# A change to a kernel

A Trainium2 kernel in raw Bass. Each change is traced through the code before it is run; then its result is given, and at the end why.

## The inputs

The reference program's inputs, by name, type and shape:

~~~text
x: float32 [8, 256, 512]
ctx_2048: float32 [8, 256, 512]
L0_xattn_Wq: float32 [512, 512]
L0_xattn_bq: float32 [512]
L0_xattn_Wkv: float32 [512, 1024]
L0_xattn_bkv: float32 [1024]
L0_xattn_Wp: float32 [512, 512]
L0_xattn_bp: float32 [512]
L0_ffn_w_gating: float32 [2, 512, 2048]
L0_ffn_w_linear: float32 [2048, 512]
~~~

## The kernel

This version passes the check below. Parts that the changes do not touch are left out, as marked.

~~~python
import concourse.bass as bass
from concourse import mybir
from contextlib import ExitStack
import math
FP32 = mybir.dt.float32
BF16 = mybir.dt.bfloat16
FP16 = mybir.dt.float16
FP8 = mybir.dt.float8e4
U8 = mybir.dt.uint8
U16 = mybir.dt.uint16
ALU = mybir.AluOpType
ACT = mybir.ActivationFunctionType
AX_X = mybir.AxisListType.X
P = 128
T = 2048
D = 512
H = 16
HD = D // H
NT = T // P
DC = D // P
# ... lines 21 to 29 left out
ROUND = 12582912.0
LN255 = math.log(255.0)
SCALE = float(1.0 / math.sqrt(HD))
# ... lines 33 to 35 left out
def wait(eng, sem, value):
    if isinstance(value, int) and value <= 0:
        return
    eng.wait_ge(sem, value)
def carry(eng, passed):
    eng.sem_inc(passed, 1)
def projections(nc, x2, c2, A_Wq, A_bq, A_Wkv, A_bkv, keep):
    k3T, vint, vsum, vscale, qint, stats, ident, identb = keep
    ctx = ExitStack()
    with ctx:
        sb = lambda name, shape, dt: ctx.enter_context(nc.sbuf_tensor(name, shape, dt))
        pb = lambda name: ctx.enter_context(nc.psum_tensor(name, [P, BANK], FP32))
        sem = lambda name: ctx.enter_context(nc.semaphore(name))
        Wkv = sb("Wkv", [P, DC, 2 * D], FP32)
        Wq = sb("Wq", [P, DC, D], FP32)
        ctx_in = sb("ctx_in", [P, 2, D], FP32)
        x_in = sb("x_in", [P, 2, D], FP32)
        ctxT = sb("ctxT", [P, 2, DC, P], FP32)
        xT = sb("xT", [P, 2, DC, P], FP32)
        bk = sb("bk", [P, D], FP32)
        bv = sb("bv", [P, D], FP32)
        bq = sb("bq", [P, D], FP32)
        kf = sb("kf", [P, H, HD], FP32)
# ... lines 59 to 64 stand in the diff
        std = sb("std", [P, 1], FP32)
        rstd = sb("rstd", [P, 1], FP32)
        kmax = sb("kmax", [P, H], FP32)
        kscale = sb("kscale", [P, H], FP32)
        krecip = sb("krecip", [P, H], FP32)
        qmax = sb("qmax", [P, H], FP32)
        qscale = sb("qscale", [P, H], FP32)
        qrecip = sb("qrecip", [P, H], FP32)
        vm4 = sb("vm4", [P, DC], FP32)
        vr4 = sb("vr4", [P, DC], FP32)
        vdiag = sb("vdiag", [P, DC, P], FP32)
        ones = sb("ones", [P, P], FP32)
        ps_ctxT = pb("ps_ctxT")
        ps_xT = pb("ps_xT")
        ps_k, ps_v, ps_q = pb("ps_k"), pb("ps_v"), pb("ps_q")
        ps_kT = [ctx.enter_context(nc.psum_tensor(f"ps_kT{i}", [P, HB, P], BF16)) for i in range(2)]
        k_cols = k3T[:, :, :].rearrange("p h (c r e) -> p h c r e", r=P, e=2)
        s_wkv, s_wq, s_bias = sem("wkv_in"), sem("wq_in"), sem("biases_in")
        s_ctx = [sem(f"ctx_in{i}") for i in range(2)]
# ... lines 84 to 86 left out
        s_k_ps, s_v_ps, s_q_ps = sem("k_in_psum"), sem("v_in_psum"), sem("q_in_psum")
        s_bn, s_mv, s_rstd, s_xn = sem("bn_done"), sem("mean_var"), sem("rstd_done"), sem("x_normalised")
        s_var, s_std = sem("variance_eps"), sem("std_done")
        s_kf, s_kmax, s_kscale, s_krecip = sem("k_biased"), sem("k_max"), sem("k_scale"), sem("k_recip")
        s_kdiv, s_kround, s_kval = sem("k_divided"), sem("k_rounded"), sem("k_value")
        s_khi, s_krest, s_kmid, s_klo = sem("k_hi"), sem("k_rest"), sem("k_mid"), sem("k_lo")
        s_kT_ps, s_k3T = sem("k_transposed_in_psum"), sem("k_transposed")
        s_vf, s_vmax = sem("v_biased"), sem("v_max")
        s_qf, s_qmax, s_qscale, s_qrecip = sem("q_biased"), sem("q_max"), sem("q_scale"), sem("q_recip")
        s_qdiv, s_qint = sem("q_divided"), sem("q_rounded")
# ... lines 97 to 101 left out
        s_stat, s_qkept, s_passed = sem("q_stats"), sem("q_scale_kept"), sem("passed")
        with nc.Block() as block:
            @block.sync
            def _(sp):
# ... lines 106 to 110 left out
                with sp.Fori(0, NT // 2 - 1) as i:
                    for p in range(2):
# ... lines 113 to 115 left out
                        sp.dma_start(ctx_in[:, p, :], c2[bass.ds((n + 2) * P, P), :]).then_inc(s_ctx[p], 16)
                        sp.wait_ge(s_xT_ps, n + 1)
                        carry(sp, s_passed)
                        sp.dma_start(x_in[:, p, :], x2[bass.ds((n + 2) * P, P), :]).then_inc(s_x[p], 16)
                for p in range(2):
                    sp.wait_ge(s_ctx[p], 16 * (NT // 2))
                    sp.wait_ge(s_x[p], 16 * (NT // 2))
            @block.gpsimd
            def _(pool):
                nc.gpsimd.memset(ident[:, :], 0.0).then_inc(s_ident0, 1)
                pool.wait_ge(s_ident0, 1)
                nc.gpsimd.affine_select(out=ident[:, :], in_=ident[:, :], compare_op=ALU.not_equal, fill=1.0,
                                        base=0, pattern=[[-1, P]], channel_multiplier=1).then_inc(s_ident, 1)
                pool.wait_ge(s_ident, 1)
                nc.gpsimd.tensor_copy(identb[:, :], ident[:, :]).then_inc(s_identb, 1)
                nc.gpsimd.memset(ones[:, :], 1.0).then_inc(s_ones, 1)
            @block.scalar
            def _(act):
                act.dma_start(Wkv[:, :, :], A_Wkv.rearrange("(c p) n -> p c n", p=P)).then_inc(s_wkv, 16)
# ... lines 135 to 147 stand in the diff
                    act.wait_ge(s_ctxT_ps, n + 1)
                    wait(act, s_v_ps, n - 1)
                    nc.scalar.copy(ctxT[:, p, :, :], ps_ctxT[:, :].rearrange("p (c t) -> p c t", c=DC)).then_inc(s_ctxT, 1)
# ... lines 151 to 169 stand in the diff
                pe.wait_ge(s_identb, 1)
                def k_transposes(n, p):
                    pe.wait_ge(s_klo, n + 1)
                    for b in range(2):
                        wait(pe, s_k3T, n * 2 - 1 + b)
                        for h in range(HB):
                            last = nc.tensor.transpose(ps_kT[b][0:PARTS * HD, h, :],
                                                       krep[:, p, b * HB + h, :, :].rearrange("t a d -> t (a d)"), identb[:, :])
                        last.then_inc(s_kT_ps, 1)
                def q_product(n, p):
                    pe.wait_ge(s_xT, n + 1)
                    wait(pe, s_qf, n)
                    for c in range(DC):
                        last = nc.tensor.matmul(ps_q[:, :], xT[:, p, c, :], Wq[:, c, :],
                                                start=(c == 0), stop=(c == DC - 1))
                    last.then_inc(s_q_ps, 1)
                def body(i, n, p):
                    pe.wait_ge(s_ctx[p], 16 * (i + 1))
                    wait(pe, s_ctxT, n)
                    for c in range(DC):
                        last = nc.tensor.transpose(ps_ctxT[:, c * P:(c + 1) * P], ctx_in[:, p, c * P:(c + 1) * P], ident[:, :])
                    last.then_inc(s_ctxT_ps, 1)
                    pe.wait_ge(s_xn, n + 1)
                    wait(pe, s_xT, n)
                    for c in range(DC):
                        last = nc.tensor.transpose(ps_xT[:, c * P:(c + 1) * P], x_in[:, p, c * P:(c + 1) * P], ident[:, :])
                    last.then_inc(s_xT_ps, 1)
# ... lines 197 to 205 stand in the diff
                        last = nc.tensor.matmul(ps_k[:, :], ctxT[:, p, c, :], Wkv[:, c, 0:D],
                                                start=(c == 0), stop=(c == DC - 1))
                    last.then_inc(s_k_ps, 1)
                    wait(pe, s_vf, n)
                    for c in range(DC):
# ... lines 211 to 224 stand in the diff
                pe.wait_ge(s_vdiag, DC)
                pe.wait_ge(s_ones, 1)
                for c in range(DC):
                    last = nc.tensor.matmul(ps_xT[:, c * P:(c + 1) * P], ones[:, :], vdiag[:, c, :], start=True, stop=True)
                last.then_inc(s_vrow, 1)
            @block.vector
            def _(dve):
# ... lines 232 to 259 stand in the diff
                    carry(dve, s_passed)
# ... lines 261 to 283 stand in the diff
                    nc.vector.tensor_tensor(kf[:, :, :], kf[:, :, :], krecip[:, :].unsqueeze(2).broadcast_to([P, H, HD]),
                                            ALU.mult).then_inc(s_kdiv, 1)
                    dve.wait_ge(s_kdiv, n + 1)
                    nc.vector.tensor_scalar(kflat, kflat, ROUND, -ROUND, ALU.add, ALU.add).then_inc(s_kround, 1)
# ... lines 288 to 309 stand in the diff
                dve.wait_ge(s_stat, 2)
                nc.vector.tensor_scalar(stats[:, 0:NT, 1, :], stats[:, 0:NT, 0, :], -1.0, None, ALU.mult).then_inc(s_stat, 1)
                dve.wait_ge(s_vmT, 1)
                nc.vector.tensor_reduce(vm4[:, :], ps_ctxT[:, :].rearrange("p (c t) -> p c t", c=DC),
                                        axis=AX_X, op=ALU.max).then_inc(s_vm4, 1)
                dve.wait_ge(s_vm4, 1)
                nc.vector.tensor_scalar(vscale[:, :], vm4[:, :], 1.0 / 127.0, 1e-8, ALU.mult, ALU.max).then_inc(s_vs, 1)
                dve.wait_ge(s_vs, 1)
                nc.vector.reciprocal(vr4[:, :], vscale[:, :]).then_inc(s_vr, 1)
                dve.wait_ge(s_vr, 1)
                for c in range(DC):
                    nc.vector.tensor_scalar(vdiag[:, c, :], ident[:, :], vr4[:, c:c + 1], None, ALU.mult).then_inc(s_vdiag, 1)
                dve.wait_ge(s_vrow, 1)
                nc.vector.tensor_tensor(Vf[:, :, :], Vf[:, :, :], ps_xT[:, :].unsqueeze(1).broadcast_to([P, NT, D]),
                                        ALU.mult).then_inc(s_vdiv, 1)
                dve.wait_ge(s_vdiv, 1)
                nc.vector.tensor_scalar(vint[:, :, :], Vf[:, :, :], ROUND, -ROUND, ALU.add, ALU.add).then_inc(s_vint, 1)
                dve.wait_ge(s_vint, 1)
                v4 = vint[:, :, :].rearrange("p (b a) d -> p b a d", a=4)
                nc.vector.tensor_tensor(vsum[:, :, :], v4[:, :, 0, :], v4[:, :, 1, :], ALU.add).then_inc(s_vpair, 1)
                dve.wait_ge(s_vpair, 1)
                nc.vector.tensor_tensor(vsum[:, :, :], vsum[:, :, :], v4[:, :, 2, :], ALU.add).then_inc(s_vpair, 1)
                dve.wait_ge(s_vpair, 2)
                nc.vector.tensor_tensor(vsum[:, :, :], vsum[:, :, :], v4[:, :, 3, :], ALU.add).then_inc(s_vsum, 1)
                dve.wait_ge(s_vsum, 1)
def attention(nc, x2, A_Wp, A_bp, A_wg, A_wl, x1_d, wg_d, wl_d, keep, x1_mv):
    k3T, vint, vsum, vscale, qint, stats, ident, identb = keep
    WG = 2 * D * F // P // NT
    WL = F * D // P // NT
# ... lines 339 to 344 left out
    with ctx:
        sb = lambda name, shape, dt: ctx.enter_context(nc.sbuf_tensor(name, shape, dt))
        sem = lambda name: ctx.enter_context(nc.semaphore(name))
        prob = sb("prob", [P, PBUF, T], U8)
        probT = sb("probT", [P, 2, NT, GROUP, P], FP16)
        qrep = sb("qrep", [P, H, PARTS, HD], BF16)
        q3T = sb("q3T", [P, H, P], BF16)
        Wp = sb("Wp", [P, DC, D], FP32)
        bp = sb("bp", [P, D], FP32)
        xres = sb("xres", [P, D], FP32)
        x1 = sb("x1", [P, D], FP32)
        attn = sb("attn", [P, DC, P], FP32)
        attnT = sb("attnT", [P, DC, P], FP32)
        rsum = sb("rsum", [P, H, HD], FP32)
# ... lines 359 to 397 left out
        def tile_loop(eng, body):
            body(0, True)
            with eng.Fori(1, NT) as t:
                body(t, False)
        with nc.Block() as block:
            @block.sync
            def _(sp):
                sp.dma_start(Wp[:, :, :], A_Wp.rearrange("(c p) n -> p c n", p=P)).then_inc(s_Wp, 16)
                sp.dma_start(bp[:, :], A_bp.partition_broadcast(P)).then_inc(s_bp, 16)
                def body(t, first):
                    if not first:
                        sp.wait_ge(s_x1, t)
                        carry(sp, s_passed)
                    sp.dma_start(xres[:, :], x2[bass.ds(t * P, P), :]).then_inc(s_xres, 16)
                tile_loop(sp, body)
            @block.gpsimd
            def _(pool):
                nc.gpsimd.memset(minus[:, :], -1024.0).then_inc(s_const, 1)
                def q_repeat(t):
                    src = qint[:, bass.ds(t * D, D)].rearrange("p (h d) -> p h d", h=H)
                    nc.gpsimd.tensor_copy(qrep[:, :, :, :], src.unsqueeze(2).broadcast_to([P, H, PARTS, HD])).then_inc(s_qrep, 1)
                q_repeat(0)
                pool.wait_ge(s_bp, 16)
                def spread(t):
                    pool.wait_ge(s_rtotal, t * NG + NG)
                    carry(pool, s_passed)
                    nc.gpsimd.tensor_copy(rsum[:, :, :], rtotal[:, :].unsqueeze(2).broadcast_to([P, H, HD])).then_inc(s_rsum, 1)
                    pool.wait_ge(s_xres, 16 * (t + 1))
                    nc.gpsimd.tensor_tensor(xres[:, :], xres[:, :], bp[:, :], ALU.add).then_inc(s_xb, 1)
                def store(t):
                    pool.wait_ge(s_x1, t + 1)
                    pool.dma_start(x1_d[bass.ds(t * P, P), :], x1[:, :]).then_inc(s_x1out, 16)
                    pool.wait_ge(s_x1out, (t + 1) * 16)
                def body(t, first):
                    wait(pool, s_wsum, t)
                    pool.dma_start(w_in[:, 0:WG], wg_flat[bass.ds(t, 1), :, :].rearrange("a p c -> p (a c)")).then_inc(s_win, 16)
                    pool.dma_start(w_in[:, WG:WC], wl_flat[bass.ds(t, 1), :, :].rearrange("a p c -> p (a c)")).then_inc(s_win, 16)
                    pool.wait_ge(s_qT, t * 2 + 2)
                    carry(pool, s_passed)
                    q_repeat(t + 1)
                    if not first:
                        spread(t - 1)
                    pool.wait_ge(s_win, t * 32 + 32)
                    carry(pool, s_passed)
                    nc.gpsimd.tensor_scalar(w_sig[:, :], w_in[:, :], E4M3_SHIFT, 0.0, ALU.mult, ALU.max).then_inc(s_wabs, 1)
                    nc.gpsimd.tensor_scalar(w_neg[:, :], w_in[:, :], -E4M3_SHIFT, 0.0, ALU.mult, ALU.max).then_inc(s_wabs, 1)
                    pool.wait_ge(s_wabs, t * 3 + 2)
                    nc.gpsimd.tensor_tensor(w_sig[:, :], w_sig[:, :], w_neg[:, :], ALU.add).then_inc(s_wabs, 1)
                    pool.wait_ge(s_wabs, t * 3 + 3)
                    carry(pool, s_passed)
                    nc.gpsimd.tensor_scalar(w_sig[:, :], w_sig[:, :], E4M3_LEAST, None, ALU.max).then_inc(s_wsig, 1)
                    pool.wait_ge(s_wsig, t + 1)
                    nc.gpsimd.tensor_tensor(w_in[:, :], w_in[:, :], w_sig[:, :], ALU.add).then_inc(s_wsum, 1)
                    pool.wait_ge(s_wsum, t + 1)
                    wait(pool, s_wout, t * 32)
                    nc.gpsimd.tensor_tensor(w_out[:, :], w_in[:, :], w_sig[:, :], ALU.subtract).then_inc(s_wr, 1)
                    pool.wait_ge(s_wr, t + 1)
                    pool.dma_start(wgd_flat[bass.ds(t, 1), :, :].rearrange("a p c -> p (a c)"), w_out[:, 0:WG]).then_inc(s_wout, 16)
                    pool.dma_start(wld_flat[bass.ds(t, 1), :, :].rearrange("a p c -> p (a c)"), w_out[:, WG:WC]).then_inc(s_wout, 16)
                    if not first:
                        store(t - 1)
                tile_loop(pool, body)
# ... lines 460 to 464 left out
            def _(pe):
                def pv_part(t, g, c):
# ... lines 467 to 470 left out
                    for kb in range(4 * c, 4 * c + 4):
                        for j in range(GROUP):
                            last = nc.tensor.matmul(pm[j * HD:(j + 1) * HD, 0:P],
                                                    vint[:, kb, g * P + j * HD:g * P + (j + 1) * HD],
# ... lines 475 to 493 left out
                def q_transposes(t, b):
                    pe.wait_ge(s_qrep, t + 1)
                    for h in range(HB):
                        last = nc.tensor.transpose(pq[0:PARTS * HD, h, :],
                                                   qrep[:, b * HB + h, :, :].rearrange("t a d -> t (a d)"), identb[:, :])
                    last.then_inc(s_qT, 1)
                def prob_transposes(t, h):
                    pe.wait_ge(s_exp, t * (2 * H) + 2 * (h + 1))
                    wait(pe, s_probT, t * H + h)
# ... lines 503 to 505 left out
                def jobs(h, t, first):
                    if h == 0:
                        if not first:
                            pe.wait_ge(s_attn, t * NG - 1)
                        q_transposes(t, 1)
                    if not first:
# ... lines 512 to 523 left out
                    for g, at in ((0, 6), (1, 10), (2, 14)):
                        if h in (at, at + 1):
                            if h == at and g == 0:
                                if first:
# ... lines 528 to 530 left out
                            if h == at and g == 1:
                                if first:
# ... lines 533 to 542 left out
                def scores(t, h, half, first):
                    if h % HB == 0 and half == 0:
                        pe.wait_ge(s_q3T, t * 2 + h // HB + 1)
                    if half == 0:
                        slot = 0
                        wait(pe, s_copy, t * H + h)
                    else:
                        slot = 1 + h % 2
                        wait(pe, s_exp, t * (2 * H) + 2 * (h - 1))
                    for u in range(2):
                        last = nc.tensor.matmul(ps[:, slot, u * BANK:(u + 1) * BANK], q3T[0:PARTS * HD, h, :],
                                                k3T[0:PARTS * HD, h, half * HALF + u * BANK:half * HALF + (u + 1) * BANK],
                                                start=True, stop=True)
                    last.then_inc(s_scores, 1)
                def body(t, first):
                    scores(t, 0, 0, first)
                    for h in range(H):
                        scores(t, h, 1, first)
                        if h >= 2:
                            prob_transposes(t, h - 2)
                        elif not first:
                            prob_transposes(t - 1, H + h - 2)
                        if h < H - 1:
                            scores(t, h + 1, 0, first)
                        jobs(h, t, first)
# ... lines 568 to 570 left out
                tile_loop(pe, body)
# ... lines 572 to 581 left out
            def _(dve):
                def totals(t, g):
                    hs = slice(g * GROUP, (g + 1) * GROUP)
                    dve.wait_ge(s_exp, t * (2 * H) + 2 * GROUP * (g + 1))
                    if g == 0:
                        wait(dve, s_rsum, t)
                    nc.vector.tensor_tensor(total[:, hs], halves[:, hs, 0], halves[:, hs, 1], ALU.add).then_inc(s_total, 1)
                    dve.wait_ge(s_total, t * NG + g + 1)
                    nc.vector.reciprocal(rtotal[:, hs], total[:, hs]).then_inc(s_rtotal, 1)
                def split_words(t, h):
                    g, j = h // GROUP, h % GROUP
                    dve.wait_ge(s_pT, t * H + h + 1)
                    wait(dve, s_pv, t * NG + g - 1)
# ... lines 595 to 599 left out
                def q_columns(t, b):
                    dve.wait_ge(s_qT, t * 2 + b + 1)
                    nc.vector.tensor_copy(q3T[0:PARTS * HD, b * HB:(b + 1) * HB, :], pq[0:PARTS * HD, :, :]).then_inc(s_q3T, 1)
                def scaled(t, g):
                    dve.wait_ge(s_pv, t * NG + g + 1)
                    if g == 0:
                        wait(dve, s_attnT, t)
                    nc.vector.tensor_scalar(attn[:, g, :], pm[:, 0:P], vscale[:, g:g + 1], None, ALU.mult).then_inc(s_attn, 1)
                def normalise(t):
                    dve.wait_ge(s_R, t + 1)
                    nc.vector.tensor_tensor(attnT[:, :, :], attn[:, :, :], pm[:, :].rearrange("p (c t) -> p c t", c=DC),
                                            ALU.mult).then_inc(s_attnT, 1)
                def residual(t):
                    dve.wait_ge(s_proj, t + 1)
                    dve.wait_ge(s_xb, t + 1)
                    nc.vector.tensor_tensor(x1[:, :], pm[:, :], xres[:, :], ALU.add).then_inc(s_x1, 1)
                    dve.wait_ge(s_x1, t + 1)
                    nc.vector.bn_stats(bn[:, :], x1[:, :]).then_inc(s_bn, 1)
                def moments(t):
                    dve.wait_ge(s_bn, t + 1)
                    carry(dve, s_passed)
                    nc.vector.bn_aggr(mv[:, :], bn[:, :]).then_inc(s_mv, 1)
                    dve.wait_ge(s_mv, t + 1)
                    nc.vector.tensor_copy(x1_mv[:, bass.ds(t, 1), :].rearrange("p a m -> p (a m)"), mv[:, :]).then_inc(s_kept, 1)
                def body(t, first):
                    wait(dve, s_bias, t * H)
                    nc.vector.tensor_copy(qs_dve[:, :, :], stats[:, bass.ds(t, 1), 1:3, :].rearrange("p a s h -> p (a s) h")).then_inc(s_qsd, 1)
                    for h in range(H):
                        dve.wait_ge(s_copy, t * H + h + 1)
                        dve.wait_ge(s_scores, t * (2 * H) + 2 * h + 2)
                        wait(dve, s_bias, t * H + h)
# ... lines 631 to 635 left out
                        wait(dve, s_exp, t * (2 * H) + 2 * (h - 3))
                        nc.vector.tensor_scalar(bias[:, h % 4:h % 4 + 1], running[:, HALF - 1:HALF], qs_dve[:, 1, h:h + 1],
                                                qs_dve[:, 0, h:h + 1], ALU.add, ALU.mult).then_inc(s_bias, 1)
                        if h >= 2:
                            split_words(t, h - 2)
                        elif not first:
# ... lines 642 to 648 left out
                        if not first:
# ... lines 650 to 653 left out
                            if h == 5:
                                normalise(t - 1)
                            if h == 9:
                                residual(t - 1)
                            if h == 10:
                                moments(t - 1)
# ... lines 660 to 662 left out
                tile_loop(dve, body)
# ... lines 664 to 668 left out
                normalise(last)
                residual(last)
                moments(last)
                dve.wait_ge(s_kept, NT)
            @block.scalar
            def _(act):
                def copy_scores(t, h):
                    act.wait_ge(s_scores, t * (2 * H) + 2 * h + 1)
                    wait(act, s_exp, t * (2 * H) + 2 * (h - 2) + 1)
                    nc.scalar.copy(copies[:, h % 2, :], ps[:, 0, :]).then_inc(s_copy, 1)
                def exps(t, h):
                    act.wait_ge(s_bias, t * H + h + 1)
                    wait(act, s_pT, t * H + h - PBUF + 1)
                    if h % GROUP == 0:
                        wait(act, s_total, (t - 1) * NG + h // GROUP + 1)
# ... lines 684 to 690 left out
                def body(t, first):
                    for h in range(H):
                        copy_scores(t, h)
                        if h > 0:
                            exps(t, h - 1)
                        else:
                            if not first:
                                exps(t - 1, H - 1)
                            wait(act, s_exp, t * (2 * H))
                            nc.scalar.copy(qs_act[:, :], stats[:, bass.ds(t, 1), 0, :].rearrange("p a h -> p (a h)")).then_inc(s_qsa, 1)
                            act.wait_ge(s_qsa, t + 1)
                tile_loop(act, body)
                exps(NT - 1, H - 1)
def ffn(nc, x1_d, wg_d, wl_d, out2, x1_mv, identb):
# ... lines 705 to 711 left out
    with ctx:
        sb = lambda name, shape, dt: ctx.enter_context(nc.sbuf_tensor(name, shape, dt))
        pb = lambda name: ctx.enter_context(nc.psum_tensor(name, [P, BANK], FP32))
        sem = lambda name: ctx.enter_context(nc.semaphore(name))
        wg = sb("wg", [P, 2, DC, F], BF16)
        wl = sb("wl", [P, HT, D], BF16)
        yT = sb("yT", [P, DC, T], BF16)
        x1 = sb("x1c", [P, NT, D], FP32)
        std = sb("std2", [P, NT], FP32)
        rstd = sb("rstd2", [P, NT], FP32)
        y8 = sb("y8", [P, 2, D], FP8)
        y16 = sb("y16", [P, 2, D], BF16)
# ... lines 724 to 730 left out
        ob = sb("ob", [P, TT, D], BF16)
        of = sb("of", [P, TT, D], FP32)
# ... lines 733 to 735 left out
        y_ps = [ps_o[i][:, 0:D // 2].bitcast(BF16).rearrange("p (c t) -> p c t", c=DC) for i in range(TT)]
# ... lines 737 to 746 left out
        with nc.Block() as block:
# ... lines 748 to 760 left out
            def _(act):
# ... lines 762 to 770 left out
                for t in range(NT):
                    act.wait_ge(s_yT_ps, t + 1)
                    nc.scalar.copy(yT[:, :, t * P:(t + 1) * P], y_ps[t % 4]).then_inc(s_yT, 1)
                def body(c, first):
                    for h in range(HT):
                        n = c * HT + h
                        b = h % 2
                        act.wait_ge(s_g, n + 1)
                        wait(act, s_gelu, n - 1)
                        nc.scalar.copy(gate[:, b, :], ps_g[b][:, :]).then_inc(s_gate, 1)
                        act.wait_ge(s_gate, n + 1)
                        wait(act, s_prod, n - 1)
                        nc.scalar.activation(gelu[:, b, :], gate[:, b, :], ACT.Gelu_apprx_tanh).then_inc(s_gelu, 1)
                    for a in range(TT):
                        act.wait_ge(s_o, c * TT + a + 1)
                        wait(act, s_of, (c - 1) * TT + a + 1)
                        nc.scalar.copy(ob[:, a, :], ps_o[a][:, :]).then_inc(s_ob, 1)
                body(0, True)
                with act.Fori(1, NC) as c:
                    body(c, False)
            @block.vector
            def _(dve):
                nc.vector.tensor_scalar(x1_mv[:, :, 1], x1_mv[:, :, 1], EPS, None, ALU.add).then_inc(s_var, 1)
                dve.wait_ge(s_std, 1)
                nc.vector.reciprocal(rstd[:, :], std[:, :]).then_inc(s_rstd, 1)
                dve.wait_ge(s_rstd, 1)
                for t in range(NT):
                    if t % TT == 0:
                        dve.wait_ge(s_x1[t // TT], 16)
                    wait(dve, s_y16, t - 1)
                    nc.vector.tensor_scalar(y8[:, t % 2, :], x1[:, t, :], x1_mv[:, t, 0:1], rstd[:, t:t + 1],
                                            ALU.subtract, ALU.mult, saturate=False).then_inc(s_y8, 1)
                    dve.wait_ge(s_y8, t + 1)
                    wait(dve, s_yT_ps, t - 1)
                    nc.vector.tensor_copy(y16[:, t % 2, :], y8[:, t % 2, :]).then_inc(s_y16, 1)
                def body(c, first, par=None):
                    for h in range(HT):
                        n = c * HT + h
                        b = h % 2
                        dve.wait_ge(s_u, n + 1)
                        nc.vector.tensor_copy(up[:, b, :], ps_u[b][:, :]).then_inc(s_up, 1)
                        dve.wait_ge(s_up, n + 1)
                        dve.wait_ge(s_gelu, n + 1)
                        nc.vector.tensor_tensor(act_b[:, b, :], gelu[:, b, :], up[:, b, :], ALU.mult).then_inc(s_prod, 1)
                        dve.wait_ge(s_prod, n + 1)
                        wait(dve, s_hid, n - 1)
                        nc.vector.tensor_scalar(sig[:, b, :], act_b[:, b, :], -E4M3_SHIFT, E4M3_LEAST,
                                                ALU.mult, ALU.max).then_inc(s_sig, 1)
                        dve.wait_ge(s_sig, 2 * n + 1)
                        nc.vector.scalar_tensor_tensor(out=sig[:, b, :], in0=act_b[:, b, :], scalar=E4M3_SHIFT,
                                                       in1=sig[:, b, :], op0=ALU.mult, op1=ALU.max).then_inc(s_sig, 1)
                        dve.wait_ge(s_sig, 2 * n + 2)
                        nc.vector.tensor_tensor(summed[:, b, :], act_b[:, b, :], sig[:, b, :], ALU.add).then_inc(s_sum, 1)
                    for a in range(TT):
                        dve.wait_ge(s_ob, c * TT + a + 1)
                        if a == 0:
                            wait(dve, s_store, c * 16)
                        nc.vector.tensor_tensor(of[:, a, :], ob[:, a, :], x1[:, c * TT + a, :], ALU.add).then_inc(s_of, 1)
                for c in range(NC):
                    body(c, c == 0, c % 2)
            @block.gpsimd
            def _(pool):
                def body(c, first):
                    for h in range(HT):
                        n = c * HT + h
                        pool.wait_ge(s_sum, n + 1)
                        wait(pool, s_lin, n - 3)
                        nc.gpsimd.tensor_tensor(hid[:, h % 4, :], summed[:, h % 2, :], sig[:, h % 2, :], ALU.subtract).then_inc(s_hid, 1)
                body(0, True)
                for c in range(1, NC):
                    body(c, False)
            @block.tensor
            def _(pe):
                def linear(c, h):
                    pe.wait_ge(s_hid, c * HT + h + 1)
                    for a in range(TT):
                        if h == 0:
                            wait(pe, s_ob, (c - 1) * TT + a + 1)
# ... lines 849 to 857 left out
                def body(c, first):
                    for h in range(HT):
                        n = c * HT + h
                        b = h % 2
                        if h % 2 == 0 and c == 0:
                            pe.wait_ge(s_w[h // 2], 48)
                        if h == 0:
                            pe.wait_ge(s_yT, TT * (c + 1))
                        wait(pe, s_gate, n - 1)
                        for k in range(DC):
                            last = nc.tensor.matmul(ps_g[b][:, :], wg[:, 0, k, h * P:(h + 1) * P],
                                                    yT[:, k, c * TC:(c + 1) * TC], start=(k == 0), stop=(k == DC - 1))
                        last.then_inc(s_g, 1)
                        wait(pe, s_up, n - 1)
                        for k in range(DC):
                            last = nc.tensor.matmul(ps_u[b][:, :], wg[:, 1, k, h * P:(h + 1) * P],
                                                    yT[:, k, c * TC:(c + 1) * TC], start=(k == 0), stop=(k == DC - 1))
                        last.then_inc(s_u, 1)
                        if h >= LAG:
                            linear(c, h - LAG)
                    for h in range(HT - LAG, HT):
                        linear(c, h)
                for t in range(NT):
                    pe.wait_ge(s_y16, t + 1)
                    wait(pe, s_yT, t - 3)
# ... lines 883 to 885 left out
                for c in range(NC):
                    body(c, c == 0)
def build(nc, A_x, A_ctx, A_Wq, A_bq, A_Wkv, A_bkv, A_Wp, A_bp, A_wg, A_wl, out):
# ... lines 889 to 891 left out
    x1_d = nc.dram_tensor("x1_scratch", (T, D), FP32, kind="Internal").ap()
    wg_d = nc.dram_tensor("wg_scratch", (2, D, F), BF16, kind="Internal").ap()
    wl_d = nc.dram_tensor("wl_scratch", (F, D), BF16, kind="Internal").ap()
    with nc.sbuf_tensor("x1_mv", [P, NT, 2], FP32) as x1_mv, nc.sbuf_tensor("identb", [P, P], BF16) as identb:
      ctx = ExitStack()
      with ctx:
        sb = lambda name, shape, dt: ctx.enter_context(nc.sbuf_tensor(name, shape, dt))
        keep = (
            sb("k3T", [P, H, T], BF16),
            sb("vint", [P, NT, D], FP16),
            sb("vsum", [P, NT // 4, D], FP16),
            sb("vscale", [P, DC], FP32),
            sb("qint", [P, (NT + 1) * D], BF16),
            sb("stats", [P, NT, 3, H], FP32),
# ... lines 906 to 909 left out
        with nc.Block() as block:
            @block.vector
            def _(dve):
                nc.vector.memset(keep[4][:, NT * D:], 0.0).then_inc(s_pad, 1)
# ... lines 914 to 934 left out
~~~

## The check

Each version is built for the chip and then run in the instruction-level simulator with its race detector on. The run must end, and the outputs must be finite and agree with the reference within bounds. A version can fail by a data race, a semaphore race, a deadlock, NaN or inf, wrong values, a read of memory that it has not written, or a refusal by the build. The simulator fills memory that was never written with NaN and refuses most reads of bytes that still belong to an earlier tile. The race detector takes semaphore waits and drains, with what follows from them, as order. Queue order serves between TensorE's matmuls and transposes, except in the row-tile case below; on another engine it does not order a compute instruction's write after an earlier compute instruction's read, whatever the distance. It also counts as data races, when nothing orders them, two engines on one PSUM bank and 32-partition quadrant, reads included; two matmuls from different row tiles of one tiling mode into one bank and quadrant; and two Pool instructions in which different Q7 cores both read or both write the same 16 partitions, the cores being counted from each operand's start partition. A wait on an engine's compute instruction covers its earlier compute instructions. Most reads of SBUF or PSUM bytes last written under another tensor's name are refused, padding included.

## Change 1, to the kernel above

~~~diff
--- before.py
+++ after.py
@@ -59,6 +59,7 @@
         qf = sb("qf", [P, H, HD], FP32)
         Vf = sb("Vf", [P, NT, D], FP32)
         vmax = sb("vmax", [P, D], FP32)
+        vpair = sb("vpair", [P, D], FP32)
         krep = sb("krep", [P, 2, H, PARTS, HD], BF16)
         bn = sb("bn", [P, 6], FP32)
         mv = sb("mv", [P, 2], FP32)
@@ -135,13 +136,19 @@
                 act.dma_start(bk[:, :], A_bkv[0:D].partition_broadcast(P)).then_inc(s_bias, 16)
                 act.dma_start(bv[:, :], A_bkv[D:2 * D].partition_broadcast(P)).then_inc(s_bias, 16)
                 act.dma_start(bq[:, :], A_bq.partition_broadcast(P)).then_inc(s_bias, 16)
-                def k_columns(i, n, p):
-                    c = i if p == 0 else i - 1
+                def k_columns(c, n, p):
                     for b in range(2):
                         act.wait_ge(s_kT_ps, n * 2 + b + 1)
                         out = k_cols[0:PARTS * HD, b * HB:(b + 1) * HB, bass.ds(c, 1), :, p]
                         nc.scalar.copy(out.rearrange("p h c r -> p h (c r)"), ps_kT[b][0:PARTS * HD, :, :]).then_inc(s_k3T, 1)
+                def k_parts(n, p):
+                    act.wait_ge(s_kval, n + 1)
+                    wait(act, s_kT_ps, (n - 1) * 2)
+                    nc.scalar.copy(krep[:, p, :, 0, :], kf[:, :, :]).then_inc(s_khi, 1)
+                    act.wait_ge(s_krest, n + 1)
+                    nc.scalar.copy(krep[:, p, :, 1, :], kf[:, :, :]).then_inc(s_kmid, 1)
                 def body(i, n, p):
+                    started = not isinstance(n, int)
                     act.wait_ge(s_var, n + 1)
                     wait(act, s_rstd, n)
                     nc.scalar.activation(std[:, :], mv[:, 1:2], ACT.Sqrt).then_inc(s_std, 1)
@@ -151,19 +158,18 @@
                     act.wait_ge(s_xT_ps, n + 1)
                     wait(act, s_q_ps, n - 1)
                     nc.scalar.copy(xT[:, p, :, :], ps_xT[:, :].rearrange("p (c t) -> p c t", c=DC)).then_inc(s_xT, 1)
-                    if not (isinstance(n, int) and n == 0):
-                        k_columns(i, n - 1, 1 - p)
-                    act.wait_ge(s_kval, n + 1)
-                    wait(act, s_kT_ps, (n - 1) * 2)
-                    nc.scalar.copy(krep[:, p, :, 0, :], kf[:, :, :]).then_inc(s_khi, 1)
-                    act.wait_ge(s_krest, n + 1)
-                    nc.scalar.copy(krep[:, p, :, 1, :], kf[:, :, :]).then_inc(s_kmid, 1)
+                    if started:
+                        k_columns(i - 1, n - 2, p)
+                    if started or n > 0:
+                        k_parts(n - 1, 1 - p)
                 for p in range(2):
                     body(0, p, p)
                 with act.Fori(1, NT // 2) as i:
                     for p in range(2):
                         body(i, i * 2 + p, p)
-                k_columns(NT // 2, NT - 1, 1)
+                k_columns(NT // 2 - 1, NT - 2, 0)
+                k_parts(NT - 1, 1)
+                k_columns(NT // 2 - 1, NT - 1, 1)
             @block.tensor
             def _(pe):
                 pe.wait_ge(s_ident, 1)
@@ -197,9 +203,6 @@
                     if isinstance(n, int) and n == 0:
                         pe.wait_ge(s_wq, 16)
                         pe.wait_ge(s_wkv, 16)
-                    else:
-                        q_product(n - 1, 1 - p)
-                        k_transposes(n - 1, 1 - p)
                     pe.wait_ge(s_ctxT, n + 1)
                     wait(pe, s_kf, n)
                     for c in range(DC):
@@ -211,14 +214,16 @@
                         last = nc.tensor.matmul(ps_v[:, :], ctxT[:, p, c, :], Wkv[:, c, D:2 * D],
                                                 start=(c == 0), stop=(c == DC - 1))
                     last.then_inc(s_v_ps, 1)
+                    q_product(n, p)
+                    if not (isinstance(n, int) and n == 0):
+                        k_transposes(n - 1, 1 - p)
                 for p in range(2):
                     body(0, p, p)
                 with pe.Fori(1, NT // 2) as i:
                     for p in range(2):
                         body(i, i * 2 + p, p)
-                q_product(NT - 1, 1)
                 k_transposes(NT - 1, 1)
-                pe.wait_ge(s_vmax, 1)
+                pe.wait_ge(s_vmax, NT + 1)
                 for c in range(DC):
                     last = nc.tensor.transpose(ps_ctxT[:, c * P:(c + 1) * P], vmax[:, c * P:(c + 1) * P], ident[:, :])
                 last.then_inc(s_vmT, 1)
@@ -232,28 +237,10 @@
                 dve.wait_ge(s_bias, 48)
                 nc.vector.tensor_scalar(bq[:, :], bq[:, :], SCALE, None, ALU.mult).then_inc(s_bq, 1)
                 dve.wait_ge(s_bq, 1)
-                def q_quantise(n, p):
-                    qflat = qf[:, :, :].rearrange("p h d -> p (h d)")
-                    dve.wait_ge(s_q_ps, n + 1)
-                    nc.vector.scalar_tensor_tensor(out=qflat, in0=ps_q[:, :], scalar=SCALE, in1=bq[:, :],
-                                                   op0=ALU.mult, op1=ALU.add).then_inc(s_qf, 1)
-                    dve.wait_ge(s_qf, n + 1)
-                    nc.vector.tensor_reduce(qmax[:, :], qf[:, :, :], axis=AX_X, op=ALU.max,
-                                            apply_absolute_value=True).then_inc(s_qmax, 1)
-                    dve.wait_ge(s_qmax, n + 1)
-                    nc.vector.tensor_scalar(qscale[:, :], qmax[:, :], 1.0 / 127.0, 1e-8, ALU.mult, ALU.max).then_inc(s_qscale, 1)
-                    dve.wait_ge(s_qscale, n + 1)
-                    nc.vector.reciprocal(qrecip[:, :], qscale[:, :]).then_inc(s_qrecip, 1)
-                    nc.vector.tensor_copy(stats[:, bass.ds(n, 1), 0, :].rearrange("p a h -> p (a h)"), qscale[:, :]).then_inc(s_qkept, 1)
-                    dve.wait_ge(s_qrecip, n + 1)
-                    nc.vector.tensor_tensor(qf[:, :, :], qf[:, :, :], qrecip[:, :].unsqueeze(2).broadcast_to([P, H, HD]),
-                                            ALU.mult).then_inc(s_qdiv, 1)
-                    dve.wait_ge(s_qdiv, n + 1)
-                    nc.vector.tensor_scalar(qint[:, bass.ds(n * D, D)], qflat, ROUND, -ROUND,
-                                            ALU.add, ALU.add).then_inc(s_qint, 1)
-                    dve.wait_ge(s_qint, n + 1)
-                    dve.wait_ge(s_qkept, n + 1)
-                def body(i, n, p):
+                nc.vector.memset(vmax[:, :], 0.0).then_inc(s_vmax, 1)
+                kflat = kf[:, :, :].rearrange("p h d -> p (h d)")
+                qflat = qf[:, :, :].rearrange("p h d -> p (h d)")
+                def moments(i, n, p):
                     dve.wait_ge(s_x[p], 16 * (i + 1))
                     nc.vector.bn_stats(bn[:, :], x_in[:, p, :]).then_inc(s_bn, 1)
                     dve.wait_ge(s_bn, n + 1)
@@ -261,23 +248,28 @@
                     nc.vector.bn_aggr(mv[:, :], bn[:, :]).then_inc(s_mv, 1)
                     dve.wait_ge(s_mv, n + 1)
                     nc.vector.tensor_scalar(mv[:, 1:2], mv[:, 1:2], EPS, None, ALU.add).then_inc(s_var, 1)
+                def normalise(n, p):
                     dve.wait_ge(s_std, n + 1)
                     nc.vector.reciprocal(rstd[:, :], std[:, :]).then_inc(s_rstd, 1)
                     dve.wait_ge(s_rstd, n + 1)
                     nc.vector.tensor_scalar(x_in[:, p, :], x_in[:, p, :], mv[:, 0:1], rstd[:, :],
                                             ALU.subtract, ALU.mult).then_inc(s_xn, 1)
-                    dve.wait_ge(s_xn, n + 1)
-                    if not (isinstance(n, int) and n == 0):
-                        q_quantise(n - 1, 1 - p)
-                    kflat = kf[:, :, :].rearrange("p h d -> p (h d)")
+                def k_biased(n):
                     dve.wait_ge(s_k_ps, n + 1)
                     wait(dve, s_klo, n)
                     nc.vector.tensor_tensor(kflat, ps_k[:, :], bk[:, :], ALU.add).then_inc(s_kf, 1)
+                def quantise(n, p):
                     dve.wait_ge(s_kf, n + 1)
                     nc.vector.tensor_reduce(kmax[:, :], kf[:, :, :], axis=AX_X, op=ALU.max,
                                             apply_absolute_value=True).then_inc(s_kmax, 1)
+                    dve.wait_ge(s_v_ps, n + 1)
+                    nc.vector.tensor_tensor(Vf[:, bass.ds(n, 1), :].rearrange("p a d -> p (a d)"), ps_v[:, :],
+                                            bv[:, :], ALU.add).then_inc(s_vf, 1)
                     dve.wait_ge(s_kmax, n + 1)
                     nc.vector.tensor_scalar(kscale[:, :], kmax[:, :], 1.0 / 127.0, 1e-8, ALU.mult, ALU.max).then_inc(s_kscale, 1)
+                    dve.wait_ge(s_q_ps, n + 1)
+                    nc.vector.scalar_tensor_tensor(out=qflat, in0=ps_q[:, :], scalar=SCALE, in1=bq[:, :],
+                                                   op0=ALU.mult, op1=ALU.add).then_inc(s_qf, 1)
                     dve.wait_ge(s_kscale, n + 1)
                     nc.vector.reciprocal(krecip[:, :], kscale[:, :]).then_inc(s_krecip, 1)
                     dve.wait_ge(s_krecip, n + 1)
@@ -288,22 +280,51 @@
                     dve.wait_ge(s_kround, n + 1)
                     nc.vector.tensor_tensor(kf[:, :, :], kf[:, :, :], kscale[:, :].unsqueeze(2).broadcast_to([P, H, HD]),
                                             ALU.mult).then_inc(s_kval, 1)
-                    dve.wait_ge(s_v_ps, n + 1)
-                    nc.vector.tensor_tensor(Vf[:, bass.ds(n, 1), :].rearrange("p a d -> p (a d)"), ps_v[:, :],
-                                            bv[:, :], ALU.add).then_inc(s_vf, 1)
+                    dve.wait_ge(s_qf, n + 1)
+                    nc.vector.tensor_reduce(qmax[:, :], qf[:, :, :], axis=AX_X, op=ALU.max,
+                                            apply_absolute_value=True).then_inc(s_qmax, 1)
+                    dve.wait_ge(s_qmax, n + 1)
+                    nc.vector.tensor_scalar(qscale[:, :], qmax[:, :], 1.0 / 127.0, 1e-8, ALU.mult, ALU.max).then_inc(s_qscale, 1)
                     dve.wait_ge(s_khi, n + 1)
                     nc.vector.tensor_tensor(kf[:, :, :], kf[:, :, :], krep[:, p, :, 0, :], ALU.subtract).then_inc(s_krest, 1)
+                    dve.wait_ge(s_qscale, n + 1)
+                    nc.vector.reciprocal(qrecip[:, :], qscale[:, :]).then_inc(s_qrecip, 1)
+                    nc.vector.tensor_copy(stats[:, bass.ds(n, 1), 0, :].rearrange("p a h -> p (a h)"), qscale[:, :]).then_inc(s_qkept, 1)
+                    dve.wait_ge(s_qrecip, n + 1)
+                    nc.vector.tensor_tensor(qf[:, :, :], qf[:, :, :], qrecip[:, :].unsqueeze(2).broadcast_to([P, H, HD]),
+                                            ALU.mult).then_inc(s_qdiv, 1)
                     dve.wait_ge(s_kmid, n + 1)
                     nc.vector.tensor_tensor(krep[:, p, :, 2, :], kf[:, :, :], krep[:, p, :, 1, :], ALU.subtract).then_inc(s_klo, 1)
+                    dve.wait_ge(s_qdiv, n + 1)
+                    nc.vector.tensor_scalar(qint[:, bass.ds(n * D, D)], qflat, ROUND, -ROUND,
+                                            ALU.add, ALU.add).then_inc(s_qint, 1)
+                    dve.wait_ge(s_qint, n + 1)
+                    dve.wait_ge(s_qkept, n + 1)
+                def v_largest(i):
+                    dve.wait_ge(s_vf, 2 * i + 2)
+                    dve.wait_ge(s_vmax, 2 * i + 1)
+                    nc.vector.tensor_reduce(vpair[:, :], Vf[:, bass.ds(2 * i, 2), :].rearrange("p n d -> p d n"), axis=AX_X,
+                                            op=ALU.max, apply_absolute_value=True).then_inc(s_vmax, 1)
+                    dve.wait_ge(s_vmax, 2 * i + 2)
+                    nc.vector.tensor_tensor(vmax[:, :], vmax[:, :], vpair[:, :], ALU.max).then_inc(s_vmax, 1)
+                def body(i, n, p):
+                    started = not (isinstance(n, int) and n == 0)
+                    moments(i, n, p)
+                    if started:
+                        k_biased(n - 1)
+                    normalise(n, p)
+                    if started:
+                        quantise(n - 1, 1 - p)
+                    if p == 0 and started:
+                        v_largest(i - 1)
                 for p in range(2):
                     body(0, p, p)
                 with dve.Fori(1, NT // 2) as i:
                     for p in range(2):
                         body(i, i * 2 + p, p)
-                dve.wait_ge(s_vf, NT)
-                nc.vector.tensor_reduce(vmax[:, :], Vf[:, :, :].rearrange("p n d -> p d n"), axis=AX_X, op=ALU.max,
-                                        apply_absolute_value=True).then_inc(s_vmax, 1)
-                q_quantise(NT - 1, 1)
+                k_biased(NT - 1)
+                quantise(NT - 1, 1)
+                v_largest(NT // 2 - 1)
                 nc.vector.reciprocal(stats[:, 0:NT, 1, :], stats[:, 0:NT, 0, :]).then_inc(s_stat, 1)
                 dve.wait_ge(s_stat, 1)
                 nc.vector.tensor_scalar(stats[:, 0:NT, 2, :], stats[:, 0:NT, 1, :], -LN255, None, ALU.mult).then_inc(s_stat, 1)
~~~

### Trace

1. The diff, hunk by hunk.
 - SBUF: adds `vpair` [P, D] FP32.
 - ACT: `k_columns(c, n, p)` takes its column block directly. `k_parts` is split out. Each body now does columns of tile n-2 and parts of tile n-1. There is a new tail.
 - PE: `q_product(n, p)` moves into its own body after V. `k_transposes(n-1)` moves to the end of the body. The final `s_vmax` wait is 17.
 - DVE: memset of `vmax`. `q_quantise` is merged into `quantise`, which now lags one tile. New `v_largest`. `wait_ge(s_xn, n + 1)` is removed. New tail.

2. Space. The persistent set is about 107,400 B per partition: k3T 65,536, vint 16,384, vsum 4,096, qint 17,408, stats 3,072, small ones. Projections, taking PARTS as 3 (hi, mid, lo), come to about 96,800 B with `vpair`, plus under 1 KiB of small tensors. That is near 200 KiB against the roughly 208 KiB usable, so 2 KiB fits. No semaphore or PSUM bank is added.

3. ACT column index. The old code stored tile n at block n//2, parity n%2. The new call `k_columns(i - 1, n - 2, p)` at i=1, p=0 gives tile 0, c=0, p=0. At i=1, p=1 it gives tile 1, c=0, p=1. At i=7, p=1 it gives tile 13, c=6, p=1. The tail gives tiles 14 and 15 at c=7, parities 0 and 1. All 16 tiles are covered once.

4. `k_parts`: tile 0 in body 1 (`n > 0`), tiles 1 to 14 in the loop, 15 in the tail. Its parity is `1 - p`, correct for n-1. Slot reuse: `wait(act, s_kT_ps, (n - 1) * 2)`. Tile 0 gives -2, skipped as an int; tile 1 gives 0; tile 2 gives 2, meaning both transposes of tile 0 are done. DVE's write of `krep[:, p, :, 2, :]` has no direct PE wait, but it follows `s_kmid`, which ACT produced after that PE wait, so order carries through.

5. Could the PE order deadlock? From n=1 on, body n needs, in turn: `s_ctx[p]` 16(i+1), `s_ctxT` n, `s_xn` n+1, `s_xT` n, `s_ctxT` n+1, `s_kf` n, `s_vf` n, `s_xT` n+1, `s_qf` n, `s_klo` n, and `s_k3T` up to 2(n-1).
 - DVE body n does moments(n), then `k_biased(n-1)`, needing `s_k_ps` n from PE body n-1. Then it does normalise(n), then quantise(n-1), needing `s_v_ps` n and `s_q_ps` n, both from PE body n-1.
 - So `s_xn` n+1 does not depend on anything later in PE body n.
 - quantise(n-1) needs `s_khi` and `s_kmid` from ACT body n, after its xT copy, which needs the PE x transposes of body n. Those come before K, V and Q in PE body n, and from DVE they wait for normalise(n), which precedes quantise(n-1) on DVE.
 - ACT body n first runs `k_columns(n-2)`, needing PE `k_transposes(n-2)` at the end of PE body n-1. That one needs `s_k3T` at most 2(n-2), from `k_columns(n-3)` in ACT body n-1.

6. By hand. Body 0: DVE gives `s_xn`=1; PE runs K, V and Q of tile 0; ACT copies ctxT and xT. Body 1: DVE does `k_biased(0)` and normalise(1); PE transposes x; ACT runs `k_parts(0)`; DVE finishes quantise(0); PE then does K, V, Q of tile 1 and `k_transposes(0)`, with `s_k3T` thresholds -1 and 0 skipped. Body 2: ACT runs `k_columns(0)` (`s_kT_ps` 1, 2), then `k_parts(1)`. Tail: PE `k_transposes(15)` needs `s_klo` 16 and `s_k3T` 29, 30. ACT supplies 30 by `k_columns(14)`, whose input came in PE body 15, before it enters `k_parts(15)`. No cycle appears.

7. The removed `s_xn` wait: can `bn_aggr` of tile n+1 overwrite `mv` while normalise(n) still reads it? On VectorE queue order does not settle this. From n=1 on, quantise(n-1) sits between and waits on `s_kmax`, posted by an instruction issued after normalise(n); that wait covers it. For n=0 there is no quantise. There `bn_stats` of tile 1 is issued after normalise(0), and `dve.wait_ge(s_bn, n + 1)` with value 2 precedes `bn_aggr`, which covers normalise(0). The same waits cover the next write of `rstd`. ACT's read of `mv` is closed by `s_std`, waited in normalise.

8. The K chain. `kf` is rewritten after `s_klo`, which follows ACT's two reads. `kmax`'s read of `kf` is waited before `kdiv`. `kscale`'s last reader is `kval`; ACT's `s_khi` and the `s_qmax` wait both cover it before the next tile. `krest` overwrites `kf` after `s_khi`. `klo` follows `s_kmid`, hence `s_krest`.

9. The Q chain. `qf` is written after `s_q_ps`, and its previous reader was closed by the `s_qint` wait ending quantise. `qmax` waits `s_qf`; `qscale` waits `s_qmax`; its two earlier readers were waited through `s_qrecip` and `s_qkept`. `qdiv` writes `qf` after `s_qrecip`, later than the `s_qmax` wait that covers the reduce's read. `qint` waits `s_qdiv`. Every value has the same arithmetic as before.

10. PSUM and operand buffers. `ps_k` is rewritten after `s_kf`, `ps_v` after `s_vf`, `ps_q` after `s_qf`. ACT overwrites `xT[p]` after `s_q_ps` n-1, meaning tile n-2's product is done; `ctxT[p]` after `s_v_ps` n-1. Each new Vector operation has at most one PSUM input, and the two-SBUF-input ones start at partition 0.

11. `v_largest`. The memset makes `s_vmax` 1. Pair i waits 2i+1, reduces to 2i+2, then maxes to 2i+3. Pair 0: 1, 2, 3; pair 3: 7, 8, 9; pair 7: 15, 16, 17. PE waits `NT + 1` = 17, exactly the last one. The `s_vf` 2i+2 wait covers both tiles. `vpair` is written before it is read, and its reuse follows the 2i+1 wait. `started and p == 0` gives pairs 0 to 6 in i=1..7, the tail pair 7. Maxima of absolute values starting from 0 give the former result. All increments are DVE's and ordered, so no ambiguous wait arises.

12. The old final `s_vf` NT wait is replaced by pair 7's 2·7+2 = 16. The later `stats` reciprocal follows the `s_qkept` 16 wait, and the in-place `Vf` multiply follows the vmax chain through PE.

13. Lines 113 to 115 (the `ctx_in` reload guard) are not printed; the changed code keeps the same PE context transposes and signals. The riskiest access is the `mv` rewrite after the lost `s_xn` wait, closed by `s_bn` for tile 1 and quantise's waits afterwards. No fault was found; a pass is forecast.

Verdict before the run: it passes the check (chance of passing: 90 in 100).

### Result

The version passed the check.

## Why change 1 passed

A near version read memory that it had not written, or went out of bounds:

~~~text
RuntimeError: Attempt to read data for sbuf tensor vmax (id: 27) accessed memory that's uninitialized
~~~

From that version to this one:

~~~diff
--- before.py
+++ after.py
@@ -224,5 +224,5 @@
                         body(i, i * 2 + p, p)
                 k_transposes(NT - 1, 1)
-                pe.wait_ge(s_vmax, NT - 1)
+                pe.wait_ge(s_vmax, NT + 1)
                 for c in range(DC):
                     last = nc.tensor.transpose(ps_ctxT[:, c * P:(c + 1) * P], vmax[:, c * P:(c + 1) * P], ident[:, :])
@@ -238,4 +238,5 @@
                 nc.vector.tensor_scalar(bq[:, :], bq[:, :], SCALE, None, ALU.mult).then_inc(s_bq, 1)
                 dve.wait_ge(s_bq, 1)
+                nc.vector.memset(vmax[:, :], 0.0).then_inc(s_vmax, 1)
                 kflat = kf[:, :, :].rearrange("p h d -> p (h d)")
                 qflat = qf[:, :, :].rearrange("p h d -> p (h d)")
@@ -301,12 +302,10 @@
                     dve.wait_ge(s_qkept, n + 1)
                 def v_largest(i):
-                    first = isinstance(i, int) and i == 0
                     dve.wait_ge(s_vf, 2 * i + 2)
-                    pair = Vf[:, bass.ds(2 * i, 2), :].rearrange("p n d -> p d n")
-                    nc.vector.tensor_reduce(vmax[:, :] if first else vpair[:, :], pair, axis=AX_X, op=ALU.max,
-                                            apply_absolute_value=True).then_inc(s_vmax, 1)
-                    if not first:
-                        dve.wait_ge(s_vmax, 2 * i)
-                        nc.vector.tensor_tensor(vmax[:, :], vmax[:, :], vpair[:, :], ALU.max).then_inc(s_vmax, 1)
+                    dve.wait_ge(s_vmax, 2 * i + 1)
+                    nc.vector.tensor_reduce(vpair[:, :], Vf[:, bass.ds(2 * i, 2), :].rearrange("p n d -> p d n"), axis=AX_X,
+                                            op=ALU.max, apply_absolute_value=True).then_inc(s_vmax, 1)
+                    dve.wait_ge(s_vmax, 2 * i + 2)
+                    nc.vector.tensor_tensor(vmax[:, :], vmax[:, :], vpair[:, :], ALU.max).then_inc(s_vmax, 1)
                 def body(i, n, p):
                     started = not (isinstance(n, int) and n == 0)
~~~

The place where this could most easily have broken is the start of the running maximum.

`v_largest(i - 1)` is called inside `dve.Fori(1, NT // 2)`, so pair 0 arrives as a loop expression. The only plain int ever passed is `NT // 2 - 1` = 7.

In the near version `first = isinstance(i, int) and i == 0` is therefore false for every pair. The branch that would write `vmax` is never emitted, and pair 0 runs `tensor_tensor(vmax, vmax, vpair, ALU.max)` on bytes nobody wrote. The message, "sbuf tensor vmax … uninitialized", names exactly that tensor.

`nc.vector.memset(vmax[:, :], 0.0)` prevents it. Zero is the neutral seed because the reduce takes absolute values.

The counts were also off: with `first` always false, pair i's reduce posts 2i+1, while the near version waits only for `2 * i`. PE's `NT - 1` = 15 is met by pair 7's reduce, before its max. These two effects were not run. Now the memset posts 1, the waits are 2i+1 and 2i+2, and PE waits for 17, the last max.

The deciding rule, that SBUF must be written before most reads of it, comes from the check and its message.

On a chip. No chip run of this version is shown, and a pass in the simulator leaves that open.

The trace in hindsight. Step 11 decided it: the memset makes `s_vmax` 1, pair i posts 2i+2 and 2i+3, and pair 7 ends at 17, the value PE waits for. It also places pairs 0 to 6 in the loop, which is why the seed had to be unconditional, though it does not draw that out.

Step 13 names the `mv` rewrite as riskiest; the near version broke on `vmax` instead. The `mv` argument in step 7 recounts correctly.

Step 2 took PARTS as 3, and step 13 rests on the unprinted `ctx_in` reload guard. The pass settles the space doubt for the build, and for the simulator the deadlock order of steps 5 and 6 and the reload guard.

To carry over. When a reduction becomes a running accumulation inside a `Fori`, check that the accumulator's first write is really emitted: an `isinstance(i, int) and i == 0` test is false for a loop expression. Recount the semaphore with the writes that remain.
